# A change to a kernel

A Trainium2 kernel in raw Bass. Each change is traced through the code before it is run; then its result is given, and at the end why.

## The inputs

From the reference program:

~~~python
kernel_name = 'mk_early_fusion_d1_tok_img768_r4_d27c3e'
~~~

The reference program's inputs, by name, type and shape:

~~~text
x: float32 [32, 3, 224, 224]
txt: float32 [32, 128, 192]
L0_tok_W: float32 [192, 768]
L0_tok_b: float32 [192]
L0_attn_Wq: float32 [192, 192]
L0_attn_Wk: float32 [192, 192]
L0_attn_Wv: float32 [192, 192]
L0_ffn_norm1_w: float32 [192]
L0_ffn_norm1_b: float32 [192]
L0_ffn_qkv_w: float32 [576, 192]
L0_ffn_qkv_b: float32 [576]
L0_ffn_proj_w: float32 [192, 192]
L0_ffn_proj_b: float32 [192]
L0_ffn_norm2_w: float32 [192]
L0_ffn_norm2_b: float32 [192]
L0_ffn_w_gate: float32 [192, 8]
L0_ffn_W1: float32 [8, 192, 768]
L0_ffn_b1: float32 [8, 768]
L0_ffn_W2: float32 [8, 768, 192]
L0_ffn_b2: float32 [8, 192]
~~~

## The kernel

This version passes the check below. Parts that the changes do not touch are left out, as marked.

~~~python
from contextlib import ExitStack
import concourse.bass as bass
from concourse import mybir
ALU = mybir.AluOpType
ACT = mybir.ActivationFunctionType
F32 = mybir.dt.float32
F16 = mybir.dt.float16
BF16 = mybir.dt.bfloat16
U32 = mybir.dt.uint32
I32 = mybir.dt.int32
AX = mybir.AxisListType
B, CH, IMG, PATCH = 32, 3, 224, 16
D, HID, E, HEADS = 192, 768, 8, 12
HD = D // HEADS
GRID = IMG // PATCH
NPATCH = GRID * GRID
NTEXT = 128
T = NPATCH + NTEXT
TP = 108
NT = T // TP
PT1 = NPATCH - TP
KA, KB = 128, D - 128
RH = D // 2
NC = HID // 128
NG3 = HEADS // 4
IMROWS = CH * PATCH
BIG = 32768.0
WSC = 64.0
EPS = 1e-5
SCALE1 = float(D) ** -0.5
SCALE2 = float(HD) ** -0.5
GR = 16
NG = B // GR
TILE = 256
NTL = (T * 2 * GR + E * (TILE - 1)) // TILE
PER_TURN = NTL // GR
# ... lines 37 to 43 stand in the diff
C_ID, C_M64, C_MQ = 0, 128, 129
C_EPS, C_POW, C_REV = 130, 133, 139
C_COS = C_REV + NT * E
C_SIN = C_COS + 2 * T
C_MASK = C_SIN + 2 * T
C_U = C_MASK + TP
C_BASE = C_U + TP
C_BT = C_BASE + NG * E
C_J = C_BT + NG * E
C_I = C_J + NJ
C_LE = C_I + NTL
C_TOK = C_LE + E * E
C_N = C_TOK + NT
XIN = 6 * 16
FRONT_STEPS, BACK_STEPS = 6, 17
FRONT = dict(
    xin=XIN, text=32,
    emb=1, tr1=1, qk1=2, v1=1, s1=1, p1t=1, pv1=1, tr2=1, qk2=3, v2=1,
    tr1h=2, v1e=1, e1=2, p1e=1, tr2h=2, qkh=3, v2e=1,
    he=1, var0=1, n0=1, tr1l=1, rm=2, m1=2, rcp=1, h1=1, var1=1, n1=1, xf=1, tr2l=1, qkl=3, fstep=FRONT_STEPS,
    eps0=1, is0=1, rs=2, eps1=3, is1=1, hb=1)
BACK = dict(
    keep=16, s=18, mt=3, st=18, pv=3, pj=1, tr3=1, gate=1, pos=1,
    nm=3, ex=18, xm=1, xh=1, th=1,
    mx=18, sums=3, inv=3, no=3, x1=1, cx=1, ch=1, var3=1, n3=1, logit=1, hot=1, tin=1, gt2=1, pos2=1, bstep=BACK_STEPS,
    rr=1, eps3=1, is3=1, xl=1, scat=96)
EXPERT = dict(
    rows0=16, rows1=16, rows2=16, up0=16, up1=16, up2=16, down0=32, down1=32, down2=32, gm=PER_TURN, gs=PER_TURN, gb=PER_TURN, ad0=32, ad1=32, ad2=32,
    x_full=PER_TURN, w1=3 * PER_TURN, o_full=PER_TURN, x_evac=PER_TURN, gelu=3 * PER_TURN, y_done=PER_TURN)
PER = FRONT | BACK | EXPERT
FROM_ZERO = ("scat", "ad0", "ad1", "ad2")
AHEAD = dict(
    SP=("xin", "text", "keep", "rows0", "rows1", "rows2", "up0", "up1", "up2", "down0", "down1", "down2"),
    PE=("emb", "tr1", "qk1", "v1", "s1", "p1t", "pv1", "tr2", "qk2", "v2", "s", "mt", "st", "pv", "pj", "tr3", "gate",
        "pos", "x_full", "w1", "o_full"),
    ACT=("tr1h", "v1e", "e1", "p1e", "tr2h", "qkh", "v2e", "nm", "ex", "xm", "xh", "th", "x_evac", "gelu"),
    DVE=("he", "var0", "n0", "tr1l", "rm", "m1", "rcp", "h1", "var1", "n1", "xf", "tr2l", "qkl", "fstep", "mx", "sums",
         "inv", "no", "x1", "var3", "n3", "logit", "hot", "tin", "gt2", "pos2", "bstep", "y_done", "gs", "gm"),
# ... lines 82 to 197 left out
            for k in range(2 * E):
                out.insert(3 * k + 2, ("stage", k))
        return out
def freed_by(turn, step):
    out = []
    for bank in turn.plan.banks[step]:
        users = [s for s in turn.plan.schedule if bank in turn.plan.banks.get(s, ())]
        here = users.index(step)
        before = [(s, 0) for s in users[:here][::-1]] + [(s, 1) for s in users[here:][::-1]]
        for s, ago in before:
            item = turn.of(s)
            if item is None:
                continue
            name = FREED[s[0]]
            out.append((name, item - ago, PER[name] if name in SINGLE else nth(s) + 1))
            break
    return out
def left_by(turn):
    out = []
    for bank in range(8):
        users = [s for s in turn.plan.schedule if bank in turn.plan.banks.get(s, ()) and turn.of(s) is not None]
        if users:
            name = FREED[users[-1][0]]
            out.append((name, turn.of(users[-1]), PER[name] if name in SINGLE else nth(users[-1]) + 1))
    return out
def build_program(nc, x, txt, tok_w, tok_b, wq, wk, wv, n1w, n1b, qkv_w, qkv_b, proj_w, proj_b, n2w, n2b,
                  w_gate, w1, b1, w2, b2, const, xbuf, w1p, qbd, out):
    with ExitStack() as ctx:
        def sb(name, shape, dt):
            return ctx.enter_context(nc.sbuf_tensor(name, shape, dt))
        def sem(name):
            return ctx.enter_context(nc.semaphore(name))
        tokW = sb("tokW", [128, PATCH // 2, D], F32)
        attWa = sb("attWa", [128, 2, 3 * D], F16)
        attWb = sb("attWb", [128, 2, 3 * D], F16)
        qkvWa = sb("qkvWa", [128, 2, 6 * 128 + D], F16)
        qkvWb = sb("qkvWb", [128, 2, 6 * 128 + D], F16)
        projW = sb("projW", [128, NG3, D], F32)
        gateW = sb("gateW", [128, 2, E], F32)
        gateb = sb("gateb", [TP, E], F32)
        b1s = sb("b1s", [128, E, NC + 1], F32)
        tokb = sb("tokb", [TP, D], F32)
        nw = sb("nw", [128, 8], F32)
        qkb = sb("qkb", [128, 6], F32)
        qmb = sb("qmb", [128, 3], F32)
        cst = sb("cst", [128, C_N], F32)
        ident = cst[:, C_ID:C_ID + 128]
        m64, mq = (cst[:, c:c + 1] for c in (C_M64, C_MQ))
        rev = cst[0:TP, C_REV:C_REV + NT * E].rearrange("p (t e) -> p t e", t=NT)
        id16 = sb("id16", [128, 128], F16)
        idb = sb("idb", [TP, TP], BF16)
        maskb = sb("maskb", [TP, TP], BF16)
        U16 = sb("U16", [TP, TP], F16)
        ones16 = sb("ones16", [TP, TP], F16)
        big16 = sb("big16", [128, TP], F16)
        ximg = sb("ximg", [128, GRID * IMG], F32)
        H = sb("H", [TP, NT, D], F32)
        Nrm = sb("Nrm", [TP, NT, D], F32)
        XT = sb("XT", [128, 3, T], F16)
        trm = sb("trm", [128, T], F16)
        tmp = sb("tmp", [RH, 2, 2, 2, T], F32)
        V1 = sb("V1", [TP, NT, D], F32)
        P1 = sb("P1", [TP, NT, T], F32)
        P1T = sb("P1T", [TP, 2, T], F32)
        st6f = sb("st6f", [TP, NT, 6], F32)
        mvf = sb("mvf", [TP, NT, 2], F32)
        vef = sb("vef", [TP, 2, NT], F32)
        rsf = sb("rsf", [TP, 2, NT], F32)
        nm1 = sb("nm1", [TP, 3, NT], F32)
        qm = sb("qm", [128, 3, T], F16)
        QA = sb("QA", [128, 3, T], F16)
        KH = sb("KH", [128, 3, T], F16)
        KL = sb("KL", [128, 3, T], F16)
        Vp = sb("Vp", [TP, NT, HEADS, 32], F32)
        HB = sb("HB", [TP, NT, D], F32)
        XB = sb("XB", [TP, NT, D], F32)
        XC = sb("XC", [TP, NT, D], F32)
        HC = sb("HC", [TP, NT, D], F32)
        X1 = sb("X1", [TP, NT, D], F32)
        NB = sb("NB", [TP, NT, D], F32)
        MX = sb("MX", [TP, NT, NG3, 128], F32)
# ... lines 279 to 303 left out
        WF1 = sb("WF1", [128, 3, W1ROW], F32)
        WB1 = WF1[:, :, 0:2 * HID].bitcast(F16)
        WB2 = sb("WB2", [128, 3, NC, D], F32)
        B2t = sb("B2t", [128, 3, D], F32)
        XtR = sb("XtR", [128, 3, 2, XROW], F32)
        Xt = XtR[:, :, :, 0:D].bitcast(F16)
        grow = sb("grow", [128, 3, 2], F32)
# ... lines 311 to 313 left out
        big = sb("big", [128, 3 * NC * TILE + 6 * D], F32)
        hid = big[:, 0:3 * NC * TILE].rearrange("p (r c t) -> p r c t", r=3, c=NC)
        Yt = big[:, 3 * NC * TILE:].rearrange("p (r s d) -> p r s d", r=3, s=2)
# ... lines 317 to 343 left out
        gate_ready, b1_add, b1_out = (sem(n) for n in ("gate_ready", "b1_add", "b1_out"))
        w1_out = [sem(f"w1_out{i}") for i in range(3)]
# ... lines 346 to 390 left out
        def w1_rows(e, part_):
            return WB1[:, e % 3, 2 * HID * part_:2 * HID * (part_ + 1)].rearrange("p (s n) -> p s n", s=2)
        for e in range(E):
            stages.append((w1[e], None, HID, w1_rows(e, 0), 0, "w1"))
            stages.append((w1[e], 64, HID, w1_rows(e, 1), 1, "w1"))
# ... lines 396 to 412 left out
            return w[:, sel, 384 * i:384 * i + 384].rearrange("p (h a d) -> p h a d", h=HEADS, a=2)
        for part_, dst, c in (("a", qkvWa, 0), ("b", qkvWb, 1)):
            for i in range(2):
                preps.append(("qkv" + part_, i, 128, D, twice(dst, 0, i), twice(dst, 1, i), nw[:, c:c + 1]))
            preps.append(("qkv" + part_, 2, 128, D, dst[:, 0, 768:], dst[:, 1, 768:], nw[:, c:c + 1]))
        for half in range(2):
            preps.append(("proj", half, 128, 288, projW[:, :, 96 * half:96 * half + 96], None, 1.0))
        def prep_view(i):
            kind, at, rows, cols, hi, lo, scale = preps[i]
            v = PS[i % 3][0:rows, 0, 0:cols]
            if kind == "tok":
                v = v.rearrange("p (w n) -> p w n", w=2)
            if kind == "proj":
                v = v.rearrange("p (g n) -> p g n", g=3)
            if kind[:3] == "qkv" and at < 2:
                v = v.rearrange("p (h a d) -> p h a d", h=HEADS, a=1).to_broadcast([128, HEADS, 2, HD])
            return v, hi, lo, scale
        N_C = [0]
        block = ctx.enter_context(nc.Block())
        @block.sync
        def _(sp):
            def const_in(dst, src):
                sp.dma_start(dst, src, allow_slow_non_contiguous=True).then_inc(c_in, 16)
                N_C[0] += 16
            def stage(i):
                src, rows, cols, dst, c0, pick = stages[i]
                if i >= 4:
                    if stages[i - 4][5] == "gate":
                        sp.wait_ge(stg_hi, i - 3)
                    else:
                        sp.wait_ge(stg_lo, low_upto(i - 3))
                if i >= ATT + 4:
                    sp.wait_ge(stg_mm, (i - 4 - ATT) // 2 + 1)
                s = slot[i % 4]
                if rows is None:
                    sp.dma_start(s[:, 0:cols], src[0:128, :]).then_inc(stg_in[i % 4], 32)
                else:
                    for r in range(2):
# ... lines 451 to 457 stand in the diff
                rows = x[number(b)].rearrange("c (h r) w -> c r h w", r=PATCH)
                for odd in range(2):
                    for c in range(CH):
                        p = IMROWS * odd + PATCH * c
                        sp.dma_start(ximg[p:p + PATCH, :].rearrange("r (h w) -> r h w", h=GRID)[:, :, 0:IMG - odd],
                                     rows[c, :, :, odd:IMG]).then_inc(S["xin"], 16)
            def text(b):
                sp.wait_ge(S["xf"], due("xf", b - 1, 1))
                apart(sp)
                sp.wait_ge(S["n1"], due("n1", b - 1, 1))
                apart(sp)
                sp.wait_ge(S["hb"], due("hb", b - 1, 1))
                apart(sp)
                sp.dma_start(H[PT1:TP, 1, :], txt[number(b), 0:TP - PT1, :]).then_inc(S["text"], 16)
                sp.dma_start(H[:, 2, :], txt[number(b), TP - PT1:NTEXT, :]).then_inc(S["text"], 16)
            def keep(b):
                sp.wait_ge(S["rr"], due("rr", b, 1))
                apart(sp)
                sp.dma_start(out[number(b)].rearrange("(t p) d -> p t d", p=TP), R[:, :, :]).then_inc(S["keep"], 16)
            def load_rows(m, i):
                sp.wait_ge(S["x_full"], due("x_full", m - 1, i + 1))
                apart(sp)
                sp.wait_ge(S["gm"], due("gm", m - 1, i + 1))
                apart(sp)
                row = sp.value_load(tab[0:1, 1, bass.ds(local(m, i), 1)], min_val=0, max_val=TRASH)
                sp.dma_start(XtR[:, i, :, :], xbuf[bass.ds(row, TILE), :].rearrange("(s p) n -> p s n", p=128)
                             ).then_inc(S[f"rows{i}"], 16)
            def load_up(m, i):
                sp.wait_ge(S["gelu"], due("gelu", m - 1, 3 * i + 3))
                apart(sp)
# ... lines 488 to 494 stand in the diff
                apart(sp)
                sp.wait_ge(S["gb"], due("gb", m - 1, i + 1))
                apart(sp)
                e = sp.value_load(tab[0:1, 0, bass.ds(local(m, i), 1)], min_val=0, max_val=E - 1)
                sp.dma_start(WB2[:, i, :, :], w2[bass.ds(e, 1), :, :].rearrange("a (c p) n -> p (a c) n", p=128)
                             ).then_inc(S[f"down{i}"], 16)
                sp.dma_start(B2t[:, i, :], b2[bass.ds(e, 1), :].to_broadcast([128, D])).then_inc(S[f"down{i}"], 16)
            def pads(g):
                sp.wait_ge(tab_set, g + 1)
                sp.wait_ge(S["scat"], due("scat", GR * (g + 1) - 1, 96))
                apart(sp)
                sp.wait_ge(S["keep"], due("keep", GR * (g + 1) - 1, 16))
                apart(sp)
                for e in range(E):
                    row = sp.value_load(tpad[0:1, e:e + 1], min_val=0, max_val=TRASH - TILE)
                    sp.dma_start(xbuf[bass.ds(row, TILE), :].rearrange("(s p) n -> p s n", p=128),
                                 zrow[:, :, :].to_broadcast([128, 2, XROW])).then_inc(pad_out, 16)
                sp.wait_ge(pad_out, 16 * (E * (g + 1) + 1))
            def run(turn, begin=None):
                plan[0] = turn.plan
                for step in turn.steps():
                    item = turn.of(step)
                    if step[0] == "stage":
                        if step[1] + 2 < 2 * E:
                            stage(EARLY + step[1] + 2)
                        if step[1] % 2 == 1 and step[1] >= 3:
                            expert_out(step[1] // 2 - 1)
                    elif step[0] == "xin":
                        if not (isinstance(item, int) and item == B - 1):
                            image(item + 1)
                        if begin is not None:
                            pads(begin)
                            for i in range(PER_TURN):
                                load_rows(GR * begin, i)
                                load_up(GR * begin, i)
                                load_down(GR * begin, i)
                    elif step[0] == "text":
                        text(item)
# ... lines 533 to 539 left out
                        load_down(item + 1, step[1])
            one_ahead(sp, "SP")
            sp.dma_start(cst[:, :], const).then_inc(k_in, 16)
            sp.wait_ge(pad_set, 1)
            sp.dma_start(tokS, tok_w.rearrange("(a p) n -> p a n", p=96)).then_inc(big_in, 16)
            sp.dma_start(qkvS, qkv_w.rearrange("(a p) n -> p a n", p=96)).then_inc(big_in, 16)
            for a in range(2):
                for g in range(NG3):
                    sp.dma_start(projS[:, a, g, :].rearrange("p (j r) -> p j r", r=32)[:, :, 0:HD],
                                 proj_w[96 * a:96 * a + 96, 64 * g:64 * g + 64].rearrange("p (j r) -> p j r", r=HD)
                                 ).then_inc(big_in, 16)
            image(0)
            sp.dma_start(nrow, n1b.rearrange("(a n) -> a n", a=1).to_broadcast([96, D])).then_inc(n_in, 16)
            sp.dma_start(sred[:, 0:6], qkv_b.rearrange("(a p) -> p a", p=96), allow_slow_non_contiguous=True).then_inc(n_in, 16)
            sp.dma_start(sred[:, 6:8], proj_b.rearrange("(a p) -> p a", p=96), allow_slow_non_contiguous=True).then_inc(n_in, 16)
            for c, v in ((0, n1w), (2, n2w), (4, n2b)):
                const_in(nw[:, c:c + 1], v[0:128].rearrange("(p a) -> p a", a=1))
                for r in range(2):
                    const_in(nw[64 * r:64 * r + 64, c + 1:c + 2], v[128:D].rearrange("(p a) -> p a", a=1))
            const_in(tokb[:, :], tok_b.rearrange("(a n) -> a n", a=1).to_broadcast([TP, D]))
            for i in range(4):
                stage(i)
            for e in range(E):
                const_in(b1s[:, e, 0:NC], b1[e].rearrange("(c p) -> p c", p=128))
            sp.wait_ge(qb_ready, 1)
            sp.dma_start(qbd.rearrange("(a p) -> p a", p=96), sred[:, 0:6], allow_slow_non_contiguous=True).then_inc(qb_out, 16)
            sp.wait_ge(qb_out, 16)
            sp.dma_start(vrow, qbd[2 * D:].rearrange("(a n) -> a n", a=1).to_broadcast([96, D])).then_inc(vr_in, 16)
            for j in range(4):
                for a in range(2):
                    sp.dma_start(qkb[32 * j + HD * a:32 * j + HD * a + HD, :],
                                 qbd[0:2 * D].rearrange("(i j d) -> j d i", j=4, d=HD)[j],
                                 allow_slow_non_contiguous=True).then_inc(qb_in, 16)
            for i in range(4, EARLY + 2):
                stage(i)
            sp.wait_ge(zero_set, 2)
            sp.dma_start(xbuf[TRASH:TRASH + TILE, :].rearrange("(s p) n -> p s n", p=128),
                         zrow[:, :, :].to_broadcast([128, 2, XROW])).then_inc(pad_out, 16)
# ... lines 578 to 590 stand in the diff
            run(Turn(BOTH, B - 1, B - 2, B - 3, B - 1 - LAG))
            run(Turn(BOTH, None, B - 1, B - 2, B - LAG))
            run(Turn(BOTH, None, None, B - 1, B + 1 - LAG))
            pads(1)
            for m in range(B + 2 - LAG, GR):
                run(Turn(TILES, None, None, None, m))
            with sp.Fori(GR, B - 1) as b:
                run(Turn(TILES, None, None, None, Batch(b)))
            run(Turn(TILES, None, None, None, B - 1, last=True))
            sp.wait_ge(S["keep"], due("keep", B - 1, 16))
        @block.gpsimd
        def _(pool):
            nc.gpsimd.memset(big[0:96, 2688:3456], 0.0).then_inc(pad_set, 1)
            nc.gpsimd.memset(Vp[:, :, :, :], 1.0).then_inc(pad_set, 1)
            nc.gpsimd.memset(MX[:, :, :, :], 0.0).then_inc(pad_set, 1)
            nc.gpsimd.memset(big16[:, :], BIG).then_inc(pad_set, 1)
            nc.gpsimd.memset(zrow[:, :, :], 0.0).then_inc(zero_set, 1)
            pool.wait_ge(zero_set, 1)
            nc.gpsimd.memset(zrow[:, :, D:D + 1], NOWHERE).then_inc(zero_set, 1)
            nc.gpsimd.memset(ones16[:, :], 1.0)
            nc.gpsimd.memset(hot16[:, NT, :], 0.0).then_inc(zero_set, 1)
            one_ahead(pool, "POOL")
            pool.wait_ge(big_in, 128)
            for i in range(PATCH // 4):
                if i >= 2:
                    pool.wait_ge(prep_full, i - 1)
                for w in range(2):
                    for a in range(2):
                        src = tokS[:, a, :].rearrange("p (r w c) -> p w c r", r=PATCH, w=PATCH)
                        for odd in range(2):
                            last = nc.gpsimd.tensor_copy(
                                tokD[:, i % 2, 2 * w + a, IMROWS * odd:IMROWS * (odd + 1)].rearrange(
                                    "p (c r) -> p c r", c=CH), src[:, 4 * i + 2 * w + odd])
                last.then_inc(tok_dup, 1)
            pool.wait_ge(k_in, 16)
            def eps(n):
                return cst[0:TP, C_EPS:C_EPS + n]
            def power(n):
                return cst[0:TP, C_POW:C_POW + n]
# ... lines 630 to 681 left out
            def scatter(b):
# ... lines 683 to 686 left out
                for k in range(2):
                    for t in range(NT):
                        nc.gpsimd.indirect_dma_start(
                            xbuf[:, :], bass.IndirectOffsetOnAxis(ap=DST[:, NT * k + t:NT * k + t + 1], axis=0),
                            XR[:, t, :], None).then_inc(S["scat"], 16)
            def gb(m, i):
# ... lines 693 to 697 left out
                for s_ in range(2):
                    last = nc.gpsimd.tensor_scalar(GB[:, i % 2, s_, :],
                                                   B2t[:, i, :], grow[:, i, s_:s_ + 1], None, ALU.mult)
                last.then_inc(S["gb"], 1)
            def add(m, i):
# ... lines 703 to 708 left out
                for s_ in range(2):
                    nc.gpsimd.indirect_dma_start(
                        rows_out, bass.IndirectOffsetOnAxis(ap=tokn[:, i, s_:s_ + 1], axis=0), Yt[:, i, s_, :], None,
# ... lines 712 to 734 left out
                        xl(b)
                    elif kind == "scat":
                        scatter(b)
                    elif kind == "gb":
                        gb(b, step[1])
                    elif kind == "ad":
                        add(b, step[1])
            run(Turn(BOTH, 0, None, None, None))
            run(Turn(BOTH, 1, 0, None, None))
            with pool.Fori(2, LAG) as b:
                run(Turn(ATTEND, Batch(b), Batch(b) - 1, Batch(b) - 2, None))
            with pool.Fori(LAG, B - 1) as b:
                run(Turn(BOTH, Batch(b), Batch(b) - 1, Batch(b) - 2, Batch(b) - LAG))
            run(Turn(BOTH, B - 1, B - 2, B - 3, B - 1 - LAG))
            run(Turn(BOTH, None, B - 1, B - 2, B - LAG))
            run(Turn(BOTH, None, None, B - 1, B + 1 - LAG))
            for m in range(B + 2 - LAG, GR):
                run(Turn(TILES, None, None, None, m))
            with pool.Fori(GR, B - 1) as b:
                run(Turn(TILES, None, None, None, Batch(b)))
            run(Turn(TILES, None, None, None, B - 1, last=True))
            for i in range(PER_TURN):
                pool.wait_ge(S[f"ad{i}"], due(f"ad{i}", B - 1, 32))
        @block.scalar
        def _(act):
            one_ahead(act, "ACT")
            act.wait_ge(k_in, 16)
            nc.scalar.activation(U16[:, :], cst[0:TP, C_U:C_U + TP], ACT.Copy)
            nc.scalar.activation(id16[:, :], ident, ACT.Copy)
            nc.scalar.activation(idb[:, :], ident[0:TP, 0:TP], ACT.Copy)
            nc.scalar.activation(maskb[:, :], cst[0:TP, C_MASK:C_MASK + TP], ACT.Copy).then_inc(act_const, 1)
            act.wait_ge(c_in, N_C[0])
            for i in range(len(preps)):
                v, hi, lo, scale = prep_view(i)
                act.wait_ge(prep_full, i + 1)
                nc.scalar.activation(hi, v, ACT.Identity, scale=scale).then_inc(prep_hi, 1)
            def stage(i):
                v, hi, lo, scale = stage_views(i)
# ... lines 773 to 779 stand in the diff
            for i in range(EARLY):
                stage(i)
            act.wait_ge(bias_ready, 1)
            act.wait_ge(pad_set, 4)
            def tr1h(b):
                act.wait_ge(S["tr1"], due("tr1", b, 1))
                act.wait_ge(S["qk2"], due("qk2", b - 1, 3))
                act.wait_ge(S["v2"], due("v2", b - 1, 1))
                ps = pair(("tr1",))
                nc.scalar.activation(XT[:, 0, :], ps[:, 0, 0:T], ACT.Copy).then_inc(S["tr1h"], 1)
                nc.scalar.activation(trm[:, :], ps[:, 1, 0:T], ACT.Identity, scale=m64).then_inc(S["tr1h"], 1)
            def tr2h(b):
                act.wait_ge(S["tr2"], due("tr2", b, 1))
                act.wait_ge(S["qk1"], due("qk1", b, 2))
                act.wait_ge(S["v1"], due("v1", b, 1))
                ps = pair(("tr2",))
                nc.scalar.activation(XT[:, 0, :], ps[:, 0, 0:T], ACT.Copy).then_inc(S["tr2h"], 1)
                nc.scalar.activation(trm[:, :], ps[:, 1, 0:T], ACT.Identity, scale=m64).then_inc(S["tr2h"], 1)
            def v1e(b):
                act.wait_ge(S["v1"], due("v1", b, 1))
                act.wait_ge(S["pv1"], due("pv1", b - 1, 1))
                ps = pair(("v1",))
                nc.scalar.activation(V1[:, 0:2, :].rearrange("p t d -> p (t d)"), ps[0:TP, 0, 0:2 * D], ACT.Copy)
                nc.scalar.activation(V1[:, 2, :], ps[0:TP, 1, 0:D], ACT.Copy).then_inc(S["v1e"], 1)
            def e1(b):
                act.wait_ge(S["p1t"], due("p1t", b - 1, 1))
                ps = pair(("s1",))
                for t in range(NT):
                    if t != 1:
                        act.wait_ge(S["m1"], due("m1", b, t // 2 + 1))
                    w = TP * (t + 1)
                    done = nc.scalar.activation(P1[:, t, 0:w], ps[0:TP, t // 2, TP * (t % 2):TP * (t % 2) + w], ACT.Exp,
                                                bias=nm1[:, 0, t:t + 1], accum_out=nm1[:, 1, t:t + 1])
                    if t:
                        done.then_inc(S["e1"], 1)
            def p1e(b):
                act.wait_ge(S["p1t"], due("p1t", b, 1))
                act.wait_ge(S["pv1"], due("pv1", b - 1, 1))
# ... lines 818 to 837 left out
            def ex(b, p):
# ... lines 839 to 843 left out
                at = 2 * (p % 9)
                nc.scalar.activation(Pr[:, at:at + 2, :], pair(("st", p))[0:TP, :, 0:T], ACT.Exp,
# ... lines 846 to 862 left out
            def ge(m, i, u):
# ... lines 864 to 867 left out
                for c in (2 * u, 2 * u + 1):
                    last = nc.scalar.activation(hid[:, i, c, :], ps[:, TILE * (c % 2):TILE * (c % 2) + TILE], ACT.Gelu,
                                                bias=WF1[:, i, 2 * HID + c:2 * HID + c + 1], scale=1.0 / WSC)
# ... lines 871 to 925 left out
        def _(dve):
# ... lines 927 to 1055 left out
            def rm(b, i):
# ... lines 1057 to 1059 left out
                for a, c in ((0, C_COS), (1, C_SIN)):
                    turn_by = cst[0:RH, c + T * i:c + T * i + T].rearrange("p (a t) -> p a t", a=1).to_broadcast([RH, 2, T])
# ... lines 1062 to 1098 left out
            def no(b, g):
# ... lines 1100 to 1103 left out
                at = rsi[:, g % 2, :]
                nc.vector.stream_shuffle(at, ps, [16 + i % 16 for i in range(32)]).then_inc(S["sums"], 1)
                dve.wait_ge(S["sums"], due("sums", b, g + 1))
                nc.vector.reciprocal(at, at).then_inc(S["inv"], 1)
                dve.wait_ge(S["inv"], due("inv", b, g + 1))
                dve.wait_ge(S["pj"], due("pj", b - 1, 1))
                nc.vector.tensor_tensor(Os[:, g, :], ps, at, ALU.mult).then_inc(S["no"], 1)
# ... lines 1111 to 1179 left out
            def row(c, n):
                return cst[0:TP, c:c + n]
            def tables(g, attended):
# ... lines 1183 to 1188 left out
                at = row(C_I, NTL)
# ... lines 1190 to 1198 left out
                        dve.wait_ge(S[f"down{i}"], due(f"down{i}", GR * g - 1, 32))
                    dve.wait_ge(pad_out, 16 * (E * g + 1))
                nc.vector.tensor_copy(tpad[:, :], carry[0:1, :])
                tab_done(nc.vector.tensor_tensor(count, carry[:, :], base, ALU.subtract))
                tab_done(nc.vector.tensor_tensor(tbj[:, :, :], deep(count, E, NJ),
                                                 row(C_J, NJ).rearrange("p (a j) -> p a j", a=1).to_broadcast([TP, E, NJ]),
                                                 ALU.is_gt))
                tab_done(nc.vector.tensor_reduce(tiles, tbj[:, :, :], AX.X, ALU.add))
                tab_done(nc.vector.tensor_tensor(tbl[:, :, :], wide_e(tiles, E),
                                                 row(C_LE, E * E).rearrange("p (e f) -> p e f", e=E), ALU.mult))
                tab_done(nc.vector.tensor_reduce(upto, tbl[:, :, :], AX.X, ALU.add))
                tab_done(nc.vector.tensor_tensor(skip, upto, tiles, ALU.subtract))
                tab_done(nc.vector.scalar_tensor_tensor(begin, skip, -float(TILE), base_t, ALU.mult, ALU.add))
                tab_done(nc.vector.tensor_tensor(tge[:, :, 1:E + 1], deep(at, NTL, E), wide_e(upto, NTL), ALU.is_ge))
                tab_done(nc.vector.tensor_tensor(toh[:, :, :], tge[:, :, 0:E], tge[:, :, 1:E + 1], ALU.subtract))
                tab_done(nc.vector.tensor_reduce(tbo[:, 0, :], tge[:, :, 1:E + 1], AX.X, ALU.add))
                tab_done(nc.vector.tensor_tensor(toh[:, :, :], wide_e(begin, NTL), toh[:, :, :], ALU.mult))
                tab_done(nc.vector.tensor_reduce(tbo[:, 1, :], toh[:, :, :], AX.X, ALU.add))
                tab_done(nc.vector.scalar_tensor_tensor(tbo[:, 2, :], at, float(TILE), tbo[:, 1, :], ALU.mult, ALU.add))
                nc.vector.tensor_scalar(tab[:, 0, :], tbo[0:1, 0, :], float(E - 1), None, ALU.min)
                nc.vector.tensor_scalar(tab[:, 1, :], tbo[0:1, 2, :], float(TRASH), float(TRASH), ALU.add,
                                        ALU.min).then_inc(tab_set, 1)
                dve.wait_ge(tab_set, g + 1)
                if g + 1 < NG:
                    restart(g + 1)
            def restart(g):
                nc.vector.tensor_copy(carry[:, :], cst[0:TP, C_BASE + E * g:C_BASE + E * g + E]).then_inc(carry_set, 1)
                dve.wait_ge(carry_set, g + 1)
            def yv(m, i):
                dve.wait_ge(S["o_full"], due("o_full", m, i + 1))
                dve.wait_ge(S["gb"], due("gb", m, i + 1))
                dve.wait_ge(S[f"ad{i}"], due(f"ad{i}", m - 1, 32))
                for s_ in range(2):
                    last = nc.vector.scalar_tensor_tensor(Yt[:, i, s_, :], bank(("W2", i, 0))[:, D * s_:D * s_ + D],
                                                          grow[:, i, s_:s_ + 1], GB[:, i % 2, s_, :], ALU.mult, ALU.add)
                last.then_inc(S["y_done"], 1)
            def gm(m, i):
                dve.wait_ge(S[f"rows{i}"], due(f"rows{i}", m, 16))
# ... lines 1237 to 1243 stand in the diff
            def run(turn):
                plan[0] = turn.plan
                fsteps[0] = bsteps[0] = 0
                for step in turn.steps():
                    kind = step[0]
                    if kind == "stage":
                        stage(EARLY + step[1])
                        continue
                    b = turn.of(step)
                    if kind == "he":
                        he(b)
                    elif kind == "st0":
                        st0(b)
                    elif kind == "st1":
                        st1(b)
                    elif kind == "st3":
                        st3(b)
                    elif kind == "n0":
                        n0(b)
                    elif kind == "n1":
                        n1(b)
                    elif kind == "xf":
                        xf(b)
                    elif kind == "n3":
                        n3(b)
                    elif kind == "tr1l":
                        turned(b, "tr1")
                    elif kind == "tr2l":
                        turned(b, "tr2")
                    elif kind == "rm":
                        rm(b, step[1])
                    elif kind == "m1":
                        m1(b)
                    elif kind == "rcp":
                        rcp(b)
                    elif kind == "h1":
                        h1(b)
                    elif kind == "qkl":
                        qkl(b, step[1])
                    elif kind == "mx":
                        mx(b, step[1])
                    elif kind == "no":
                        no(b, step[1])
                    elif kind == "x1":
                        x1(b)
                    elif kind == "gt1":
                        gt1(b)
                    elif kind == "gt2":
                        gt2(b)
                    elif kind == "pos2":
                        pos2(b)
                    elif kind == "gm":
                        gm(b, step[1])
                    elif kind == "yv":
                        yv(b, step[1])
                assert turn.front is None or fsteps[0] == FRONT_STEPS, fsteps
                assert turn.close is None or bsteps[0] == BACK_STEPS, bsteps
            dve.wait_ge(zero_set, 3)
            restart(0)
            nc.vector.tensor_copy(token[:, :], cst[0:TP, C_TOK:C_TOK + NT])
            run(Turn(BOTH, 0, None, None, None))
            dve.wait_ge(stg_mm, 1 + E)
            nc.vector.tensor_copy(b1s[:, :, NC], cst[:, C_REV:C_REV + E])
            nc.vector.tensor_tensor(b1s[:, :, 0:NC], b1s[:, :, 0:NC],
                                    PS[3][:, 1, 0:E * NC].rearrange("p (e c) -> p e c", e=E), ALU.add).then_inc(b1_add, 1)
            run(Turn(BOTH, 1, 0, None, None))
            with dve.Fori(2, LAG - 1) as b:
                run(Turn(ATTEND, Batch(b), Batch(b) - 1, Batch(b) - 2, None))
            tables(0, LAG - 3)
            run(Turn(ATTEND, LAG - 1, LAG - 2, LAG - 3, None))
            with dve.Fori(LAG, B - 1) as b:
                run(Turn(BOTH, Batch(b), Batch(b) - 1, Batch(b) - 2, Batch(b) - LAG))
            run(Turn(BOTH, B - 1, B - 2, B - 3, B - 1 - LAG))
            run(Turn(BOTH, None, B - 1, B - 2, B - LAG))
            run(Turn(BOTH, None, None, B - 1, B + 1 - LAG))
            tables(1, B - 1)
            for m in range(B + 2 - LAG, GR):
                run(Turn(TILES, None, None, None, m))
            with dve.Fori(GR, B) as b:
                run(Turn(TILES, None, None, None, Batch(b)))
        @block.tensor
        def _(pe):
            one_ahead(pe, "PE")
            pe.wait_ge(k_in, 16)
            pe.wait_ge(big_in, 128)
            def turn_twice(ps, c0, src, n):
                nc.tensor.transpose(ps[:, c0:c0 + n], src[:, D - 128:D], ident[0:n, 0:n])
                return nc.tensor.transpose(ps[0:KB, c0:c0 + n], src[:, KA:D], ident[0:n, 0:n])
            for i, (kind, at, rows, cols, _hi, _lo, _sc) in enumerate(preps):
                ps = PS[i % 3][:, 0, :]
                if i >= 3:
                    if preps[i - 3][5] is None:
                        pe.wait_ge(prep_hi, i - 2)
                    else:
                        pe.wait_ge(prep_lo, sum(q[5] is not None for q in preps[0:i - 2]))
                if kind == "tok":
                    pe.wait_ge(tok_dup, i + 1)
                    for n in range(4):
                        last = nc.tensor.transpose(ps[0:96, 96 * n:96 * n + 96], tokD[:, i % 2, n, :], ident[0:96, 0:96])
                elif kind == "qkva":
                    for a in range(2):
                        last = nc.tensor.transpose(ps[:, 96 * a:96 * a + 96], qkvS[:, 2 * at + a, 0:KA], ident[0:96, 0:96])
                elif kind == "qkvb":
                    for a in range(2):
                        last = turn_twice(ps, 96 * a, qkvS[:, 2 * at + a, :], 96)
                else:
                    pe.wait_ge(proj_ready, 1)
                    for g in range(NG3):
                        last = nc.tensor.transpose(ps[:, 96 * g:96 * g + 96], projS[:, at, g, :], ident[0:96, 0:96])
# ... lines 1353 to 1367 left out
            def stage(k):
# ... lines 1369 to 1373 left out
                for c in range(NC):
                    out_ap = PS[3][:, 1, NC * e + c:NC * e + c + 1]
# ... lines 1376 to 1433 left out
            def s1(turn, b):
# ... lines 1435 to 1437 left out
                for t in range(NT):
                    w = TP * (t + 1)
                    at = ps[0:TP, t // 2, TP * (t % 2):TP * (t % 2) + w]
                    for j in range(2):
                        nc.tensor.matmul(at, tmp[:, 0, j, 0, TP * t:w], tmp[:, 1, j, 0, 0:w], start=j == 0, stop=False)
                    last = nc.tensor.matmul(at[:, TP * t:w], idb[:, :], maskb[:, :], start=False, stop=True)
# ... lines 1444 to 1508 left out
            def pv(turn, b, g):
# ... lines 1510 to 1513 left out
                for kt in range(NT):
                    for j in range(4):
                        at = 2 * ((6 * g + 2 * kt + j // 2) % 9) + j % 2
                        last = nc.tensor.matmul(ps[32 * j:32 * j + 32, 0:T], Vp[:, kt, 4 * g + j, :], Pr[:, at, :],
# ... lines 1518 to 1554 left out
            def w1_unit(turn, m, i, u):
# ... lines 1556 to 1560 left out
                for c in (2 * u, 2 * u + 1):
                    w = [WB1[:, i, HID * k + 128 * c:HID * k + 128 * c + 128] for k in range(4)]
# ... lines 1563 to 1566 left out
            def w2_half(turn, m, i, s_):
# ... lines 1568 to 1571 left out
                last = chain(bank(("W2", i, 0))[:, D * s_:D * s_ + D],
                             [(hid[:, i, c, 128 * s_:128 * s_ + 128], WB2[:, i, c, :]) for c in range(NC)])
# ... lines 1574 to 1649 left out
def shape_constants():
    import numpy as np
    c = np.zeros((128, C_N), np.float32)
    p = np.arange(128)
    c[:, C_ID:C_ID + 128] = np.eye(128, dtype=np.float32)
    c[:, C_M64] = p >= 64
    c[:, C_MQ] = p % 32 >= HD
    j = np.arange(RH, dtype=np.float32)
    theta = np.power(np.float32(10000.0), np.float32(-2.0) * j / np.float32(D), dtype=np.float32)
    ang = np.arange(T, dtype=np.float32)[None, :] * theta[:, None]
    for i, scale in enumerate((SCALE1, 1.0)):
        c[0:RH, C_COS + T * i:C_COS + T * i + T] = np.cos(ang) * np.float32(scale)
        c[0:RH, C_SIN + T * i:C_SIN + T * i + T] = np.sin(ang) * np.float32(scale)
    q, k = np.arange(TP)[:, None], np.arange(TP)[None, :]
    c[0:TP, C_MASK:C_MASK + TP] = np.where(k <= q, 0.0, -1.0e30)
    c[:, C_EPS:C_POW] = EPS
    c[:, C_POW:C_REV] = -0.5
    c[:, C_REV:C_COS] = np.tile(np.arange(E, 0, -1, dtype=np.float32), NT)[None, :]
    c[:, C_U:C_U + TP] = (p[:, None] < np.arange(TP)[None, :])
    at = np.arange(NG * E, dtype=np.float32) * CAP
    c[:, C_BASE:C_BT] = at
    c[:, C_BT:C_J] = at - TRASH
    c[:, C_J:C_J + NJ] = np.arange(NJ) * TILE
    c[:, C_I:C_I + NTL] = np.arange(NTL)
    e = np.arange(E)
    c[0:TP, C_TOK:C_N] = np.arange(TP)[:, None] + TP * np.arange(NT)[None, :]
    c[:, C_LE:C_TOK] = (e[None, :] <= e[:, None]).reshape(-1)
    return c
def kernel(**inputs):
    import numpy as np
    import concourse.bacc as bacc
    from concourse.bass_utils import run_bass_kernel_spmd as run
    nc = bacc.Bacc("TRN2", target_bir_lowering=False, num_devices=1)
    nc.disable_value_cache = True
    arrays, args = {}, []
    for name in _INS:
        a = np.ascontiguousarray(inputs[name])
        arrays[f"in_{name}"] = a
        args.append(nc.dram_tensor(f"in_{name}", a.shape, mybir.dt.from_np(a.dtype), kind="ExternalInput").ap())
    arrays["in_const"] = shape_constants()
# ... lines 1690 to 1696 stand in the diff
~~~

## The check

Each version is built for the chip and then run in the instruction-level simulator with its race detector on. The run must end, and the outputs must be finite and agree with the reference within bounds. A version can fail by a data race, a semaphore race, a deadlock, NaN or inf, wrong values, a read of memory that it has not written, or a refusal by the build. The simulator fills memory that was never written with NaN and refuses most reads of bytes that still belong to an earlier tile. The race detector takes semaphore waits and drains, with what follows from them, as order. Queue order serves between TensorE's matmuls and transposes, except in the row-tile case below; on another engine it does not order a compute instruction's write after an earlier compute instruction's read, whatever the distance. It also counts as data races, when nothing orders them, two engines on one PSUM bank and 32-partition quadrant, reads included; two matmuls from different row tiles of one tiling mode into one bank and quadrant; and two Pool instructions in which different Q7 cores both read or both write the same 16 partitions, the cores being counted from each operand's start partition. A wait on an engine's compute instruction covers its earlier compute instructions. Most reads of SBUF or PSUM bytes last written under another tensor's name are refused, padding included.

## Change 1, to the kernel above

~~~diff
--- before.py
+++ after.py
@@ -37,7 +37,9 @@
 CAP = T * GR + TILE
 NJ = -(-T * GR // TILE)
 TRASH = NG * E * CAP
-W1ROW = 2 * HID + NC + 1
+PIECES = 4
+PIECE = (2 * HID + NC + 1 + PIECES - 1) // PIECES
+W1ROW = PIECES * PIECE
 XROW = D + 4
 NOWHERE = 16384.0
 LAG = GR + 3
@@ -451,7 +453,10 @@
                         sp.dma_start(s[64 * r:64 * r + 64, 0:cols], src[128:D, :]).then_inc(stg_in[i % 4], 16)
             def expert_out(e):
                 sp.wait_ge(stg_lo, low_upto(EARLY + 2 * e + 2))
-                sp.dma_start(w1p[e, :, 0:2 * HID], WF1[:, e % 3, 0:2 * HID]).then_inc(w1_out[e % 3], 16)
+                k = PIECES - 1
+                sp.dma_start(w1p[e, 0:k].rearrange("k p n -> p k n"),
+                             WF1[:, e % 3, 0:k * PIECE].rearrange("p (k n) -> p k n", k=k)).then_inc(w1_out[e % 3], 16)
+                sp.dma_start(w1p[e, k, :, 0:2 * HID - k * PIECE], WF1[:, e % 3, k * PIECE:2 * HID]).then_inc(w1_out[e % 3], 16)
             def image(b):
                 sp.wait_ge(S["emb"], due("emb", b - 1, 1))
                 apart(sp)
@@ -488,7 +493,8 @@
                 sp.wait_ge(S["gm"], due("gm", m - 1, i + 1))
                 apart(sp)
                 e = sp.value_load(tab[0:1, 0, bass.ds(local(m, i), 1)], min_val=0, max_val=E - 1)
-                sp.dma_start(WF1[:, i, :], w1p[bass.ds(e, 1), :, :].rearrange("a p n -> (a p) n")
+                sp.dma_start(WF1[:, i, :].rearrange("p (k n) -> p k n", k=PIECES),
+                             w1p[bass.ds(e, 1), :, :, :].rearrange("a k p n -> p (a k) n")
                              ).then_inc(S[f"up{i}"], 16)
             def load_down(m, i):
                 sp.wait_ge(S["o_full"], due("o_full", m - 1, i + 1))
@@ -578,13 +584,14 @@
             run(Turn(BOTH, 0, None, None, None))
             expert_out(E - 1)
             sp.wait_ge(b1_add, 1)
-            sp.dma_start(w1p[:, :, 2 * HID:].rearrange("e p n -> p e n"), b1s[:, :, :]).then_inc(b1_out, 16)
+            at = 2 * HID - (PIECES - 1) * PIECE
+            sp.dma_start(w1p[:, PIECES - 1, :, at:at + NC + 1].rearrange("e p n -> p e n"), b1s[:, :, :]).then_inc(b1_out, 16)
             run(Turn(BOTH, 1, 0, None, None))
             with sp.Fori(2, LAG - 1) as b:
                 run(Turn(ATTEND, Batch(b), Batch(b) - 1, Batch(b) - 2, None))
             sp.wait_ge(b1_out, 16)
             for r in range(3):
-                sp.wait_ge(w1_out[r], 16 * len(range(r, E, 3)))
+                sp.wait_ge(w1_out[r], 32 * len(range(r, E, 3)))
             run(Turn(ATTEND, LAG - 1, LAG - 2, LAG - 3, None), begin=0)
             with sp.Fori(LAG, B - 1) as b:
                 run(Turn(BOTH, Batch(b), Batch(b) - 1, Batch(b) - 2, Batch(b) - LAG))
@@ -773,7 +780,7 @@
                 act.wait_ge(stg_in[i % 4], 32 * (i // 4 + 1))
                 if i >= EARLY + 6:
                     e = (i - EARLY) // 2
-                    act.wait_ge(w1_out[e % 3], 16 * (e // 3))
+                    act.wait_ge(w1_out[e % 3], 32 * (e // 3))
                 if i == EARLY:
                     act.wait_ge(nb_ready, 1)
                 nc.scalar.activation(hi, v, ACT.Identity, scale=scale).then_inc(stg_hi, 1)
@@ -1237,7 +1244,7 @@
                 dve.wait_ge(S[f"up{i}"], due(f"up{i}", m, 16))
                 dve.wait_ge(S[f"ad{i}"], due(f"ad{i}", m - 1, 32))
                 nc.vector.tensor_copy(tokn[:, i, :], XtR[:, i, :, D])
-                nc.vector.scalar_tensor_tensor(grow[:, i, :], XtR[:, i, :, D + 1], WF1[:, i, W1ROW - 1:W1ROW],
+                nc.vector.scalar_tensor_tensor(grow[:, i, :], XtR[:, i, :, D + 1], WF1[:, i, 2 * HID + NC:2 * HID + NC + 1],
                                                XtR[:, i, :, D + 3], ALU.is_equal, ALU.mult).then_inc(S["gs"], 1)
                 dve.wait_ge(S["gs"], due("gs", m, i + 1))
                 nc.vector.tensor_tensor(grow[:, i, :], grow[:, i, :], XtR[:, i, :, D + 2], ALU.add).then_inc(S["gm"], 1)
@@ -1690,7 +1697,7 @@
     args.append(nc.dram_tensor("in_const", (128, C_N), F32, kind="ExternalInput").ap())
     out = nc.dram_tensor("out", (B, T, D), F32, kind="ExternalOutput").ap()
     xbuf = nc.dram_tensor("xbuf", (TRASH + TILE, XROW), F32, kind="Internal").ap()
-    w1p = nc.dram_tensor("w1p", (E, 128, W1ROW), F32, kind="Internal").ap()
+    w1p = nc.dram_tensor("w1p", (E, PIECES, 128, PIECE), F32, kind="Internal").ap()
     qbd = nc.dram_tensor("qbd", (3 * D,), F32, kind="Internal").ap()
     build_program(nc, *args, xbuf, w1p, qbd, out)
     return run(nc, [arrays], core_ids=[0]).results[0]["out"]
~~~

### Trace

1. Hunks in order.
- Constants: `W1ROW` goes from `2 * HID + NC + 1` to `PIECES * PIECE`. It sets the row length of `WF1`.
- `expert_out`: one store into `w1p` becomes two, each adding 16 to `w1_out[e % 3]`.
- `load_up`: the load of `WF1[:, i, :]` takes four pieces from a 4-D `w1p`, adding 16 to `up{i}`.
- SP prologue: the `b1s` store goes to piece 3 from column `at`, and the final `w1_out` waits use 32 per expert.
- ACT `stage`: the wait goes from 16 to `32 * (e // 3)`.
- DVE `gm`: the column index `W1ROW - 1` becomes `2 * HID + NC`.
- `kernel`: `w1p` becomes `(E, PIECES, 128, PIECE)`, an Internal DRAM tensor.

2. Numbers. HID is 768 and NC is 6, so the payload is 1536 + 7 = 1543 columns. `PIECE` is (1543 + 3) // 4 = 1546 // 4 = 386. `W1ROW` is 4 * 386 = 1544. The row therefore has one more column than the payload. `WF1` grows by 3 * 4 = 12 bytes per partition, a small growth. `WB1` still bitcasts columns 0:1536 to 3072 halves, so its indices do not move.

3. `expert_out` shapes. With `k = 3`, `w1p[e, 0:3]` is (3, 128, 386), rearranged to (128, 3, 386). The source `WF1[:, e % 3, 0:1158]` split by 3 is (128, 3, 386). The second store has 1536 - 1158 = 378 columns on each side: `w1p[e, 3, :, 0:378]` from `WF1[..., 1158:1536]`. Both keep partitions in dim 0 of the SBUF side and step inside the row afterwards, which is the form that the Trainium skill requires of an SBUF-side DMA pattern. The shapes agree.

4. Can the wait on `w1_out` be met by a mixture of the wrong DMAs? The two stores of one expert share a semaphore, so a partial count proves nothing; only the full 32 does.
- Slot 0 takes experts 0, 3 and 6. At e = 3 (i = EARLY + 6 and + 7) ACT waits for 32, and only expert 0's two stores have been issued on that semaphore.
- Expert 3's stores follow `sp.wait_ge(stg_lo, low_upto(EARLY + 2 * e + 2))`, which needs stages after that ACT wait. No increment of expert 3 can fill the count.
- At e = 6 the wait is 64, with 32 + 32 issued. Slot 1 runs the same way over experts 1, 4 and 7; slot 2 over 2 and 5.
- The final waits are 32 * 3 = 96 for r = 0 and 1, and 64 for r = 2, the exact totals. The counts are consistent and reachable.

5. Could overwriting `WF1` slot r race with the second store's read? The ACT wait for 32 covers both stores of the earlier expert, so the new high part is written after both have finished. The low parts' producer is in lines left out. Its gating is not altered by the diff, and nothing is concluded from it.

6. `b1s` store. `at` is 1536 - 3 * 386 = 378. The destination is `w1p[:, 3, :, 378:385]`, seven columns, rearranged to (128, 8, 7); `b1s` is [128, 8, 7]. It is disjoint from the 0:378 store, so no order between them is needed. SP waits for `b1_out` at 16 before the turn with `begin=0`, in which the first `load_up` stands. Order between these writes and the load is closed by that wait and by the three `w1_out` waits.

7. Does the load land biases where readers expect them? Piece 3 column 378 goes to `WF1` column 3 * 386 + 378 = 1536. The Gelu bias reads `2 * HID + c`, columns 1536 to 1541. The expert tag in `b1s[:, :, NC]` lands at 1542. `gm` now reads `2 * HID + NC` = 1542; `W1ROW - 1` would have been 1543, so that edit follows the padded row. These values are right.

8. `load_up` shape. `w1p[bass.ds(e, 1)]` is (1, 4, 128, 386). Merging `(a k)` with a = 1 gives (128, 4, 386) and steps 386, 49408 and 1. The destination is 1544 = 4 * 386 columns. One DMA adds 16, and `due("up{i}", m, 16)` is unchanged. Piece length is 1544 bytes, so the descriptor count is 512 per side over 16 engines, well below 65,535. The form is legal.

9. Who writes every byte that this load reads? For each expert the source covers pieces 0 to 3, columns 0:386. Pieces 0, 1 and 2 are written whole. In piece 3, columns 0:378 come from `expert_out` and 378:385 from the `b1s` store. Column 385 has no printed writer. `w1p` is an Internal tensor passed only as a DRAM scratch, and no memset or other DMA to it is printed. That leaves 128 words per expert, 4 bytes each, never written.

10. Does anything close this? `load_up` takes `WF1[:, i, :]` whole, so the transfer names column 385 of piece 3 and copies it to column 1543 of `WF1`. No printed compute reads column 1543: weights stop at 1535, biases at 1541, the tag at 1542. The NaN fill therefore cannot reach the output through printed lines. The fault would be the DMA's own read of unwritten DRAM, which the stated check names as a failure. Before the change the row held exactly 1543 columns, all written by the two stores, so no such read existed.

11. Remaining places. The first affected load is m = 0, i = 0, issued inside `run(..., begin=0)`, for whichever expert the table selects; every expert has the hole, so data does not matter. `load_up` keeps its waits on `gelu` and `gm`, so the slot reuse order stands. No PSUM bank is touched.

12. Weighing. Counts, shapes, order and values all close. The only fault is the rounded-up row: 1544 columns are loaded, 1543 are stored. It is met on every schedule at the first `load_up`. The remaining doubt is whether the simulator objects to a DMA source whose unwritten word is merely copied and never consumed. The forecast is a read of never-written memory.

Verdict before the run: it reads memory that it has not written, or goes out of bounds (chance of passing: 27 in 100).

### Result

The version produced NaN or inf.

~~~text
NonfiniteError: w1p has 128 nan elements, 0.06476683937823835%
~~~

## Trying a fix

Steps 9 and 10 found it: the message's 128 nan elements are column 385 of piece 3, one per partition. Its 0.06476683937823835% is 128 of 4 * 128 * 386 = 197632, one expert's `load_up` source. A repair must store that column before `begin=0`; `zrow` supplies zeros without more SBUF.

~~~diff
--- before.py
+++ after.py
@@ -587,8 +587,11 @@
             at = 2 * HID - (PIECES - 1) * PIECE
             sp.dma_start(w1p[:, PIECES - 1, :, at:at + NC + 1].rearrange("e p n -> p e n"), b1s[:, :, :]).then_inc(b1_out, 16)
+            sp.dma_start(w1p[:, PIECES - 1, :, at + NC + 1:PIECE].rearrange("e p n -> p e n"),
+                         zrow[:, 0, 0:E].rearrange("p (e n) -> p e n", e=E),
+                         allow_slow_non_contiguous=True).then_inc(b1_out, 16)
             run(Turn(BOTH, 1, 0, None, None))
             with sp.Fori(2, LAG - 1) as b:
                 run(Turn(ATTEND, Batch(b), Batch(b) - 1, Batch(b) - 2, None))
-            sp.wait_ge(b1_out, 16)
+            sp.wait_ge(b1_out, 32)
             for r in range(3):
                 sp.wait_ge(w1_out[r], 32 * len(range(r, E, 3)))
~~~

The new store fills column 385 of piece 3 for all eight experts, and `b1_out` at 32 covers both stores before the first `load_up`. SP has already waited for `zero_set` at 2, so `zrow` is ready; columns 0 to 7 are zeros. The counts of `up{i}` and the SBUF total stay. The remaining risks are the one-word access pattern, the declaration of `zrow`, which is left out, and a fault hidden behind the NaN refusal. A pass is likely. Chance of passing: 86 in 100.

The patched version passed the check.

The run confirms that a written padding column satisfies the check; it was not run on a chip. The patch cures the fault at its source and gives up nothing of the change, at the price of one small store. "A repair must store that column" is too strong: by the printed lines a load that leaves the column out would also do, though none was run. The wait at 32 was not tested apart from the store.

## Why change 1 failed

The stated check fills unwritten memory with NaN, and the message shows that a DMA's source is tested even where its word is only copied. Before the change the row was as long as its payload.

On a chip (not run) the stray word would land in `WF1` column 1543, which no printed compute reads: weights end at 1535, biases at 1541, the tag is 1542. On the printed lines, only the checker objects.

The trace in hindsight. The forecast had the right fault, though the run reports it as NaN or inf and not under the verdict's heading of unwritten memory. Step 9 decided it: "Column 385 has no printed writer". Step 12's open doubt, whether the simulator objects to a word that is "merely copied and never consumed", is settled: it does, naming `w1p`. Step 10's view that the NaN cannot reach the output through printed lines is not contradicted, since the message names `w1p` and not `out`. Step 4 leans partly on the body of `low_upto`, which is left out, and step 5 leaves the producer of the low parts open. The patched version leaves the `w1_out` counts of 32 alone, and it passes.

To carry over. When a row is padded, here so that it splits into equal pieces, add up the columns that the stores write and compare them with what a whole-row load reads; in this simulator a padding word that is only copied by a DMA still fails if nothing wrote it.
